# A change to a kernel

A Trainium2 kernel in raw Bass. Each change is traced through the code before it is run; then its result is given, and at the end why.

## The inputs

From the reference program:

~~~python
kernel_name = 'mk_decoder_preln_d4_seqx_r4_7c845e'
~~~

The reference program's inputs, by name, type and shape:

~~~text
x: float32 [16, 128, 256]
ctx_1024: float32 [16, 128, 256]
mask_BxS2_bf1: bool [16, 128]
mask_BxSxS2_bk0: bool [16, 128, 128]
L0_attn_Wq: float32 [256, 256]
L0_attn_Wk: float32 [256, 256]
L0_attn_Wv: float32 [256, 256]
L0_attn_Wp: float32 [256, 256]
L0_attn_bp: float32 [256]
L0_xattn_Wq: float32 [256, 256]
L0_xattn_bq: float32 [256]
L0_xattn_Wk: float32 [256, 256]
L0_xattn_bk: float32 [256]
L0_xattn_Wv: float32 [256, 256]
L0_xattn_bv: float32 [256]
L0_xattn_Wo: float32 [256, 256]
L0_xattn_bo: float32 [256]
L0_ffn_router_w: float32 [8, 256]
L0_ffn_w_gate: float32 [8, 512, 256]
L0_ffn_w_up: float32 [8, 512, 256]
L0_ffn_w_down: float32 [8, 256, 512]
L1_attn_qkv_w: float32 [768, 256]
L1_attn_o_w: float32 [256, 256]
L1_attn_norm1_w: float32 [256]
L1_attn_norm2_w: float32 [256]
L1_attn_in_w: float32 [64, 256]
L1_attn_out_w: float32 [256, 64]
L1_attn_A_log: float32 [64, 16]
L1_attn_Bp_w: float32 [16, 64]
L1_attn_Cp_w: float32 [16, 64]
L1_attn_dt_w: float32 [64, 64]
L1_attn_dt_b: float32 [64]
L1_attn_gate_w: float32 [64, 256]
L1_xattn_Wq: float32 [256, 256]
L1_xattn_Wkv: float32 [512, 256]
L1_xattn_Wo: float32 [256, 256]
L1_xattn_nbias: float32 [1]
L1_ffn_shared_gate: float32 [512, 256]
L1_ffn_shared_up: float32 [512, 256]
L1_ffn_shared_down: float32 [256, 512]
L1_ffn_gate_w: float32 [8, 256, 512]
L1_ffn_up_w: float32 [8, 256, 512]
L1_ffn_down_w: float32 [8, 512, 256]
L1_ffn_router_w: float32 [8, 256]
L1_ffn_routing_bias: float32 [8]
L2_attn_Wq: float32 [256, 1024]
L2_attn_Wk: float32 [256, 1024]
L2_attn_Wv: float32 [256, 1024]
L2_attn_Wo: float32 [1024, 256]
L2_attn_bo: float32 [256]
L2_ffn_W1: float32 [256, 1024]
L2_ffn_b1: float32 [1024]
L2_ffn_quantum_phases: float32 [1024]
L2_ffn_quantum_weights_real: float32 [1024]
L2_ffn_quantum_weights_imag: float32 [1024]
L2_ffn_W2: float32 [1024, 256]
L2_ffn_b2: float32 [256]
L3_attn_Wq: float32 [256, 256]
L3_attn_bq: float32 [256]
L3_attn_Wk: float32 [2, 256, 256]
L3_attn_bk: float32 [2, 256]
L3_attn_Wv: float32 [2, 256, 256]
L3_attn_bv: float32 [2, 256]
L3_attn_Wo: float32 [256, 256]
L3_attn_bo: float32 [256]
L3_attn_ln_g: float32 [256]
L3_attn_ln_b: float32 [256]
L3_xattn_Wq: float32 [256, 1024]
L3_xattn_Wk: float32 [256, 1024]
L3_xattn_Wv: float32 [256, 1024]
L3_xattn_Wk_ip: float32 [256, 1024]
L3_xattn_Wv_ip: float32 [256, 1024]
L3_xattn_Wk_ap: float32 [256, 1024]
L3_xattn_Wv_ap: float32 [256, 1024]
L3_xattn_Wo: float32 [1024, 256]
L3_xattn_bo: float32 [256]
L3_xattn_rel_k: float32 [33, 64]
L3_xattn_rel_v: float32 [33, 64]
L3_xattn_alpha: float32 []
L3_xattn_beta: float32 []
L3_ffn_W1: float32 [1024, 256]
L3_ffn_b1: float32 [1024]
L3_ffn_W2: float32 [256, 1024]
L3_ffn_b2: float32 [256]
~~~

## The kernel

This version passes the check below. Parts that the changes do not touch are left out, as marked.

~~~python
from contextlib import ExitStack
import numpy as np
import concourse.bass as bass
from concourse import mybir
ALU = mybir.AluOpType
ACT = mybir.ActivationFunctionType
AX = mybir.AxisListType
F32 = mybir.dt.float32
BF16 = mybir.dt.bfloat16
F32R = mybir.dt.float32r
U8 = mybir.dt.uint8
U32 = mybir.dt.uint32
P = 128
NB = 16
D = 256
DC = D // P
H = 16
HD = D // H
HC = H // DC
GB = 4
NG = NB // GB
GT = GB * P
# ... lines 23 to 25 left out
        self.eng, self.sem, self.n, self.base = eng, sem, 0, None
    def sig(self, ins):
        self.n += 1
        ins.then_inc(self.sem, 1)
        return ins
    def wait(self):
        self.eng.wait_ge(self.sem, self.n if self.base is None else self.base + self.n)
    def do(self, ins):
        self.sig(ins)
        self.wait()
    def enter(self, var, per, start=0):
        self.before, self.per, self.n = self.n, per, 0
# ... lines 38 to 47 left out
    def sb(self, name, shape, dt=F32):
        return self.ctx.enter_context(self.nc.sbuf_tensor(f"{self.tag}_{name}", shape, dt))
    def ps(self, name, shape, dt=F32):
        return self.ctx.enter_context(self.nc.psum_tensor(f"{self.tag}_{name}", shape, dt))
    def sem(self, name):
        self.sems.append(self.nc.alloc_semaphore(name=f"{self.tag}_{name}"))
        return self.sems[-1]
# ... lines 55 to 63 left out
def all_row_stats(nc, dve, step, G, st6, batches=range(NB), rows=None):
    rows = G.x if rows is None else rows
    for b in batches:
        ins = nc.vector.bn_stats(out=st6[:, b * 6:(b + 1) * 6], in_=rows[:, b * D:(b + 1) * D])
    step.do(ins)
    for b in batches:
        ins = nc.vector.bn_aggr(out=G.mv[:, b * 2:b * 2 + 2], in_=st6[:, b * 6:(b + 1) * 6])
# ... lines 71 to 94 left out
    G.ready[tag] = L
    G.ahead = G.ahead + L.loads
# ... lines 97 to 100 left out
        held, G.held = G.held[::-1], []
        R.close(*held)
def means(G):
    return G.mv[:, :].rearrange("p (b k) -> p k b", k=2)[:, 0, :]
def variances(G):
    return G.mv[:, :].rearrange("p (b k) -> p k b", k=2)[:, 1, :]
def setup(nc, G, A):
    R = Region(nc, "setup")
    s_load, s_step, s_pool, s_zero = [R.sem(f"x{g}_loaded") for g in range(NG)], R.sem("dve_step"), R.sem("pool_step"), R.sem("zeros_ready")
# ... lines 110 to 112 left out
    def _(sp):
        for g in range(NG):
            sp.dma_start(G.x[:, g * GB * D:(g + 1) * GB * D].rearrange("p (b d) -> p b d", b=GB),
                         A["x"][g * GB:(g + 1) * GB].rearrange("b p d -> p b d")).then_inc(s_load[g], 16)
        for dst, src, sem in G.ahead:
# ... lines 118 to 124 stand in the diff
    def _(pool):
        step = Step(pool, s_pool)
        nc.gpsimd.memset(G.zeros[:, :], 0.0).then_inc(s_zero, 1)
        step.sig(nc.gpsimd.memset(G.ident[:, :], 0.0))
        step.sig(nc.gpsimd.memset(G.triu[:, :], 1.0))
# ... lines 130 to 133 left out
        step.sig(nc.gpsimd.affine_select(out=G.ident[:, :], in_=G.ident[:, :], compare_op=ALU.not_equal, fill=1.0,
                                         base=0, pattern=[[-1, P]], channel_multiplier=1))
        step.sig(nc.gpsimd.affine_select(out=G.triu[:, :], in_=G.triu[:, :], compare_op=ALU.is_ge, fill=0.0,
                                         base=0, pattern=[[1, P]], channel_multiplier=-1))
        step.sig(nc.gpsimd.affine_select(out=G.neg_upper[:, :], in_=G.neg_upper[:, :], compare_op=ALU.is_ge,
                                         fill=-1e30, base=0, pattern=[[-1, P]], channel_multiplier=1))
        step.do(nc.gpsimd.affine_select(out=G.headmask[:, :], in_=G.headmask[:, :], compare_op=ALU.is_ge, fill=0.0,
                                        base=0, pattern=[[-HD, HC]], channel_multiplier=1))
        step.do(nc.gpsimd.affine_select(out=G.headmask[:, :], in_=G.headmask[:, :], compare_op=ALU.is_ge, fill=0.0,
                                        base=HD - 1, pattern=[[HD, HC]], channel_multiplier=-1))
# ... lines 144 to 146 left out
        step = Step(dve, s_step)
# ... lines 148 to 152 left out
    R = Region(nc, "finish")
# ... lines 154 to 165 left out
def transposed_attention(nc, G, A, tag, kind, w, cross=False, out_bias=False):
    relu2 = kind == "relu2"
    early = tag in G.ready
    L = G.ready.pop(tag) if early else attention_loads(nc, G, A, tag)
# ... lines 170 to 174 left out
    G.ahead = []
    R = Region(nc, tag)
    rstd, std, nmr = R.sb("rstd", [P, NB]), R.sb("std", [P, NB]), R.sb("minus_mean", [P, NB])
    st6 = R.sb("st6", [P, 6 * NB])
    mask2, ones2, den_eps = R.sb("mask2", [P, 2]), R.sb("ones2", [P, 64]), R.sb("den_eps", [P, 1])
    xn, xnT = ([R.sb(f"{n}{i}", [P, D]) for i in range(2)] for n in ("xn", "xnT"))
    qk, bd = ([R.sb(f"{n}{i}", [P, 2 * D]) for i in range(2)] for n in ("qk", "bd"))
    V = [R.sb(f"V{i}", [P, 2 * D]) for i in range(4)]
# ... lines 183 to 198 left out
    o_done, den_ready, oT_ready, y_done, biased, x_ready = (R.sem(n) for n in (
        "o_done", "den_ready", "oT_ready", "y_done", "x_biased", "x_ready"))
# ... lines 201 to 208 left out
        for dst, src, sem in loads:
# ... lines 210 to 213 left out
    def _(pool):
        step = Step(pool, p_step)
# ... lines 216 to 235 left out
        def mask_b(b):
            pool.wait_ge(pb_raw, b + 1)
            half = PTb[b % 2][:, :].rearrange("p (h t) -> p h t", h=8)
            nc.gpsimd.tensor_tensor(half, half, G.triu[:, :].unsqueeze(1).to_broadcast([P, 8, P]), ALU.mult).then_inc(pb_ready, 1)
# ... lines 240 to 252 left out
    def _(pe):
# ... lines 254 to 293 left out
        def weigh_values(b):
# ... lines 295 to 299 left out
            for part in range(2):
                for c in range(DC):
                    for e in range(2):
                        for r in range(4):
                            h = 8 * c + 2 * r + e
                            pos = heads(c, r) + e
                            PT = PTa[b % 2] if r < 2 else PTb[b % 2]
# ... lines 307 to 331 left out
    def _(act):
# ... lines 333 to 369 left out
        def square(b, half):
            act.wait_ge((pa_raw, pb_raw)[half], b + 1)
            PT = (PTa, PTb)[half][b % 2][:, :]
# ... lines 373 to 396 left out
    def _(dve):
        step = Step(dve, s_step)
        def normalise(b):
            if b >= 2:
                dve.wait_ge(xt_done, b - 1)
            nc.vector.tensor_scalar(xn[b % 2][:, :], G.x[:, b * D:(b + 1) * D], G.mv[:, b * 2:b * 2 + 1], rstd[:, b:b + 1],
                                    ALU.subtract, ALU.mult).then_inc(xn_ready, 1)
# ... lines 404 to 406 left out
        nc.vector.scalar_tensor_tensor(nmr[:, :], means(G), -1.0, rstd[:, :], ALU.mult, ALU.mult).then_inc(rstd_ready, 1)
# ... lines 408 to 422 left out
        def take_scores(b, half):
# ... lines 424 to 431 left out
            else:
                nc.vector.tensor_tensor(P3, S3, G.triu[:, :].unsqueeze(1).to_broadcast([P, 8, P]), ALU.mult).then_inc(pa_ready, 1)
# ... lines 434 to 470 left out
def softmax_attention(nc, G, A, tag, kind, w, normed="layer", cross=False, biased=False, out_bias=False, saved=None, ahead=()):
    masked = kind == "masked"
    early = tag in G.ready
    L = G.ready.pop(tag) if early else attention_loads(nc, G, A, tag[:3])
    wq, wk, wv, wo = (L.t[n] for n in ("Wq", "Wk", "Wv", "Wo"))
    loads, loaded, NL = ([] if early else L.loads) + G.ahead, L.loaded, L.count()
    G.ahead = []
# ... lines 478 to 480 left out
        G.ahead = []
    R = Region(nc, tag)
    st6 = R.sb("st6", [P, 6 * NB])
    mask2 = R.sb("mask2", [P, 2])
    xn, xnT, oT = ([R.sb(f"{n}{i}", [P, D]) for i in range(2)] for n in ("xn", "xnT", "oT"))
    qk, bd = ([R.sb(f"{n}{i}", [P, 2 * D]) for i in range(2)] for n in ("qk", "bd"))
    NV = 5
    V = [R.sb(f"V{i}", [P, 2 * D]) for i in range(NV)]
    Pn, PT = ([R.sb(f"{n}{i}", [P, H * P]) for i in range(2)] for n in ("Pn", "PT"))
    nmx, den, rden = ([R.sb(f"{n}{i}", [P, H]) for i in range(2)] for n in ("nmx", "den", "rden"))
    if normed == "layer":
        rstd, std = R.sb("rstd", [P, NB]), R.sb("std", [P, NB])
    else:
        nw, std, rstd = L.t["norm"], R.sb("std", [P, NB]), R.sb("rstd", [P, NB])
# ... lines 495 to 504 left out
    zeroed, masks_ready, std_ready, weights_ready = (R.sem(n) for n in ("values_zeroed", "masks_ready", "std_ready", "weights_ready"))
# ... lines 506 to 510 left out
    o_done, oT_ready, y_done, x_biased, x_ready = (R.sem(n) for n in ("o_done", "oT_ready", "y_done", "x_biased", "x_ready"))
# ... lines 512 to 518 left out
        for dst, src, sem in loads:
# ... lines 520 to 522 left out
    def _(pool):
        step = Step(pool, p_step)
        for i in range(NV):
            nc.gpsimd.memset(V[i][:, :], 0.0).then_inc(zeroed, 1)
# ... lines 527 to 556 left out
    def _(pe):
        pe.wait_ge(loaded, NL)
        pe.wait_ge(zeroed, NV)
# ... lines 560 to 725 left out
    def _(dve):
        step = Step(dve, s_step)
        step.do(nc.vector.tensor_reduce(mask2[:, :], two_heads(G), AX.X, ALU.add))
        step.do(nc.vector.tensor_scalar(mask2[:, :], mask2[:, :], scale, None, ALU.mult))
        def normalise_layer(b):
            dve.wait_ge(saved_ready, b // GB + 1)
            xb = G.x[:, b * D:(b + 1) * D]
            nc.vector.tensor_scalar(xb, xb, G.mv[:, b * 2:b * 2 + 1], rstd[:, b:b + 1], ALU.subtract, ALU.mult).then_inc(layer_ready, 1)
        def normalise(b):
# ... lines 735 to 737 left out
            if normed == "layer":
                nc.vector.tensor_scalar(xn[b % 2][:, :], xb, G.mv[:, b * 2:b * 2 + 1], rstd[:, b:b + 1],
                                        ALU.subtract, ALU.mult).then_inc(xn_ready, 1)
            else:
                dve.wait_ge(layer_ready, b + 1)
                nc.vector.tensor_scalar(xn[b % 2][:, :], xb, G.rrms[:, b:b + 1], None, ALU.mult).then_inc(xn_ready, 1)
# ... lines 744 to 747 left out
        if normed == "rms":
            step.do(nc.vector.tensor_tensor(ms[:, :], variances(G), rstd[:, :], ALU.mult))
            nc.vector.tensor_tensor(ms[:, :], ms[:, :], rstd[:, :], ALU.mult).then_inc(ms_ready, 1)
# ... lines 751 to 757 left out
        dve.wait_ge(zeroed, NV)
# ... lines 759 to 795 left out
        def maxima(b, r):
            dve.wait_ge(s_done, b + 1)
            nc.vector.tensor_reduce(nmx[b % 2][:, 4 * r:4 * r + 4], psS[:, r * 512:(r + 1) * 512].rearrange("p (h k) -> p h k", h=4),
                                    AX.X, ALU.max, negate=True).then_inc(max_ready, 1)
# ... lines 800 to 863 left out
def normalised_transpose(nc, G, tag, xT, router=None, logits=None, router_bias=None, loads=(), loaded=None):
    T, NPAIR, NBUF = NB * P, NB // 2, 4
    R = Region(nc, tag)
    rstd, std = R.sb("rstd", [P, NB]), R.sb("std", [P, NB])
    xn = [R.sb(f"xn{i}", [P, 2 * D]) for i in range(NBUF)]
    psX = [R.ps(f"psX{i}", [P, 512]) for i in range(NBUF)]
# ... lines 870 to 878 left out
    def _(sp):
# ... lines 880 to 883 left out
        for dst, src, *own in loads:
            sp.dma_start(dst, src).then_inc(own[0] if own else loaded, 16)
# ... lines 886 to 888 left out
    def _(dve):
        dve.wait_ge(std_ready, 1)
        nc.vector.reciprocal(rstd[:, :], std[:, :]).then_inc(rstd_ready, 1)
# ... lines 892 to 931 left out
    def _(act):
        nc.scalar.activation(std[:, :], variances(G), ACT.Sqrt, bias=G.neg1e5[:, 0:1]).then_inc(std_ready, 1)
        for n in range(NPAIR):
            act.wait_ge(xt_done, n + 1)
            nc.scalar.activation(xT[:, :].rearrange("p (c n) -> p c n", c=DC)[:, :, n * 2 * P:(n + 1) * 2 * P],
                                 psX[n % NBUF][:, :].rearrange("p (c t) -> p c t", c=DC), ACT.Copy).then_inc(xT_ready, 1)
    R.close()
SEG = (77, 16, 35)
# ... lines 940 to 942 left out
IN3 = H * 64
SEG_ROWS = [sum(SEG[:s]) * NB for s in range(3)]
KEY_UNITS = [(s, j) for s in range(3) for j in range(IN3 // P)]
VALUE_TILES = [(s, r0, min(P, NB * SEG[s] - r0)) for s in range(3) for r0 in range(0, NB * SEG[s], P)]
E, F = 8, 512
FC = F // P
WE = 2 * DC * F + FC * D
NT = (2 * NB * P - E) // P + E
def experts(nc, G, A, tag, softmax_router, shared, keys=False, values=()):
    NS = NB if shared else 0
    n_experts = E + (1 if shared else 0)
# ... lines 954 to 960 stand in the diff
    rb = R.sb("rb", [P, E]) if tag + "_rbias" in A else None
    rstd, std = R.sb("rstd", [P, NB]), R.sb("std", [P, NB])
    prob, t1, t2, oh1, oh2, hot, slot, first, counts = (R.sb(n, [P, NB * E]) for n in (
        "prob", "t1", "t2", "oh1", "oh2", "hot", "slot", "first", "counts"))
    m1, m2, key, w1, w2, s1, s2 = (R.sb(n, [P, NB]) for n in ("m1", "m2", "key", "w1", "w2", "s1", "s2"))
    row1, row2 = R.sb("row1", [P, NB], U32), R.sb("row2", [P, NB], U32)
    order, tiles, ends, base = (R.sb(n, [P, E]) for n in ("order", "tiles", "ends", "base"))
    cum, full, past_end = R.sb("cum", [P, 64]), R.sb("full", [P, E * NB]), R.sb("past_end", [P, NT * (E - 1)])
# ... lines 969 to 1006 stand in the diff
        vw_loaded, vv_done, vv_taken = (R.sem(n) for n in ("value_weights_loaded", "values_done", "values_taken"))
        vv_stored = [R.sem(f"values{i}_stored") for i in range(2)]
    block = R.block()
    NR = 16 * (2 if rb is not None else 1)
    NALL = NS + NT
    @block.sync
    def _(sp):
# ... lines 1014 to 1016 left out
        if keys:
            for s, n in enumerate(("", "_ip", "_ap")):
                sp.dma_start(wk[s][:, :], A["l3x_Wk" + n]).then_inc(kw_loaded, 16)
        if shared:
            sp.dma_start(W[:, E * WE:(E + 1) * WE], A[tag + "_w"][E]).then_inc(shared_loaded, 16)
        for e in range(E):
            sp.dma_start(W[:, e * WE:(e + 1) * WE], A[tag + "_w"][e]).then_inc(w_loaded, 16)
        def store_keys(n):
            sp.wait_ge(kk_taken, (n + 1) * HU)
            half = G.KD[n // 2].rearrange("p (b h m) -> p b h m", b=GB, h=2)[:, :, n % 2, :]
            sp.dma_start(half, halves[n].rearrange("p (b m) -> p b m", b=GB)).then_inc(kk_stored[n % 2], 16)
        def load_values():
            sp.dma_start(ck[:, :], A["ctx_packed"]).then_inc(vw_loaded, 16)
            for g in values:
                sp.dma_start(wv[g], A["l3x_Wv" + ("", "_ip", "_ap")[g]]).then_inc(vw_loaded, 16)
# ... lines 1032 to 1043 stand in the diff
        if values and not keys:
# ... lines 1045 to 1057 stand in the diff
            for i in range(2):
                sp.wait_ge(kk_stored[i], 16 * NG)
        if values:
            for n, (s, r0, m) in enumerate(value_tiles):
                sp.wait_ge(vv_taken, 2 * (n + 1))
                sp.dma_start(G.VD[SEG_ROWS[s] + r0:SEG_ROWS[s] + r0 + m, :], Vs[n % 2][0:m, :]).then_inc(vv_stored[n % 2], 16)
            for i in range(2):
                sp.wait_ge(vv_stored[i], 16 * ((len(value_tiles) + 1 - i) // 2))
        sp.wait_ge(r_loaded, NR)
        sp.wait_ge(w_loaded, 16 * E)
        if shared:
# ... lines 1069 to 1076 stand in the diff
            nc.gpsimd.memset(order[:, e:e + 1], float(E - e)).then_inc(const_ready, 1)
        nc.gpsimd.memset(onesf[:, :], 1.0).then_inc(const_ready, 1)
# ... lines 1079 to 1099 stand in the diff
        pe.wait_ge(const_ready, E + 3)
        def xT_of(b, c):
            o = (b % NXT) * D + c * P
            return xT[:, o:o + P]
        def transpose_x(b):
            pe.wait_ge(xn_ready, b + 1)
# ... lines 1106 to 1112 stand in the diff
            for c in range(DC):
                ins = nc.tensor.matmul(psR[:, b * E:(b + 1) * E], xT_of(b, c), rw[:, c * E:(c + 1) * E], start=(c == 0), stop=(c == DC - 1))
            ins.then_inc(r_done, 1)
# ... lines 1116 to 1120 left out
        def count():
            pe.wait_ge(chosen, 1)
            nc.tensor.matmul(psC[:, 0:NB * E], G.triu[:, :], hot[:, :], start=True, stop=True)
            nc.tensor.matmul(psC[:, NB * E:2 * NB * E], onesf[:, :], hot[:, :], start=True, stop=True).then_inc(c_done, 1)
        def transpose_rows(k):
            pe.wait_ge(x_loaded[k % NX], 16 * (k // NX + 1))
# ... lines 1127 to 1130 left out
            ins.then_inc(xt2_done, 1)
# ... lines 1132 to 1137 left out
        def gate(n):
            if n >= NS:
                pe.wait_ge(XT_ready, n - NS + 1)
# ... lines 1141 to 1158 left out
        def down(n):
            pe.wait_ge(hT_ready, n + 1)
            if n >= 1:
                pe.wait_ge(y_ready if n - 1 >= NS else x_ready, n - NS if n - 1 >= NS else n)
# ... lines 1163 to 1189 left out
        if keys:
            for n in range(8, EARLY * HU):
                key_unit(n)
            pe.wait_ge(kk_taken, EARLY * HU)
# ... lines 1194 to 1210 left out
        def banks_free():
            pe.wait_ge(sg_ready, NALL)
            pe.wait_ge(h_ready, NALL)
            pe.wait_ge(hT_ready, NALL)
            pe.wait_ge(XT_ready, NT)
            pe.wait_ge(y_ready, NT)
# ... lines 1217 to 1233 left out
    def _(act):
        nc.scalar.activation(std[:, :], variances(G), ACT.Sqrt, bias=G.neg1e5[:, 0:1]).then_inc(std_ready, 1)
        for b in range(NB):
# ... lines 1237 to 1239 left out
            nc.scalar.activation(xT[:, (b % NXT) * D:(b % NXT + 1) * D], psX[b % 2][:, 0:D], ACT.Copy).then_inc(xT_ready, 1)
# ... lines 1241 to 1252 left out
        def take_rows(k):
            act.wait_ge(xt2_done, k + 1)
            if k >= 2:
                act.wait_ge(u_done, NS + k - 1)
            nc.scalar.activation(XT[k % 2][:, :], psX[k % 2][:, 0:D], ACT.Copy).then_inc(XT_ready, 1)
# ... lines 1258 to 1270 left out
        if keys:
            act.wait_ge(kk_stored[1], 16 * EARLY // 2)
# ... lines 1273 to 1279 left out
        if keys:
            act.wait_ge(y_done, NALL)
            for n in range(EARLY * HU, len(units)):
                take_keys(n)
        if values:
            act.wait_ge(y_done, NALL)
# ... lines 1286 to 1292 left out
    def _(dve):
        step = Step(dve, s_step)
# ... lines 1295 to 1299 left out
        def wide(t):
            return t[:, :].unsqueeze(2).to_broadcast(wide3)
        step.do(nc.vector.memset(cum[:, :], 1.0))
        step.do(nc.vector.tensor_tensor_scan(which[:, :], cum[:, 0:NT], cum[:, 0:NT], -1.0, ALU.mult, ALU.add))
# ... lines 1304 to 1311 stand in the diff
        p3 = by_token(prob)
        if rb is not None:
            step.do(nc.vector.tensor_tensor(p3, logits, rb[:, :].unsqueeze(1).to_broadcast(wide3), ALU.add))
            logits = p3
        if softmax_router:
            step.do(nc.vector.tensor_reduce(m1[:, :], logits, AX.X, ALU.max))
            nc.vector.tensor_tensor(p3, logits, wide(m1), ALU.subtract).then_inc(shifted, 1)
# ... lines 1319 to 1321 left out
        def best(src, mx, hot_):
            tmp = by_token(t1)
            step.do(nc.vector.tensor_reduce(mx[:, :], src, AX.X, ALU.max))
            step.do(nc.vector.tensor_tensor(tmp, src, wide(mx), ALU.is_equal))
            step.do(nc.vector.tensor_tensor(tmp, tmp, order[:, :].unsqueeze(1).to_broadcast(wide3), ALU.mult))
            step.do(nc.vector.tensor_reduce(key[:, :], tmp, AX.X, ALU.max))
# ... lines 1328 to 1365 left out
        step.do(nc.vector.tensor_reduce(which[:, :], past3, AX.X, ALU.add))
        step.do(nc.vector.tensor_scalar(which[:, :], which[:, :], float(WE), None, ALU.mult))
        nc.vector.tensor_copy(offset[:, :], which[:, :]).then_inc(offset_ready, 1)
# ... lines 1369 to 1374 left out
        def take_y(n):
            dve.wait_ge(y_done, n + 1)
            if n < NS:
                xb = G.x[:, n * D:(n + 1) * D]
                nc.vector.tensor_tensor(xb, xb, psY[:, 0:D], ALU.add).then_inc(x_ready, 1)
            else:
                k = n - NS
# ... lines 1382 to 1388 stand in the diff
            elif n == 0:
                product(0)
# ... lines 1391 to 1402 stand in the diff
        step.do(nc.vector.bn_stats(out=st6[:, b * 6:(b + 1) * 6], in_=G.x[:, b * D:(b + 1) * D]))
        for b in range(NB):
            step.sig(nc.vector.bn_aggr(out=G.mv[:, b * 2:b * 2 + 2], in_=st6[:, b * 6:(b + 1) * 6]))
# ... lines 1406 to 1413 left out
def selective_scan(nc, G, A, saved):
# ... lines 1415 to 1417 left out
    L = G.ready.pop("scan")
    inw, gatew, dtw, dtb, outw, alog, nw, bdB, bdC = (L.t[n] for n in ("in", "gate", "dtw", "dtb", "out", "Alog", "norm", "B", "C"))
    loaded, NL = L.loaded, L.count()
# ... lines 1421 to 1426 stand in the diff
    xn, hT, zg, u = ([R.sb(f"{n}{i}", [P, size]) for i in range(2)] for n, size in (
        ("xn", 2 * D), ("hT", 2 * D), ("zg", 2 * P), ("u", ST * P)))
# ... lines 1429 to 1433 left out
    psX, psZ, psY0, psY1 = (R.ps(n, [P, 512]) for n in ("psX", "psZ", "psY0", "psY1"))
# ... lines 1435 to 1437 left out
    zeroed, aexp_ready, am_ready, ms_ready, root_ready, rrms_ready = (R.sem(n) for n in (
        "zeroed", "aexp_ready", "am_ready", "mean_square_ready", "root_ready", "rrms_ready"))
    xn_ready, xT_done, hT_ready, z_done, z_ready, gate_exp, dt_done, v_ready, abs_ready, exp_ready, log_ready = (R.sem(n) for n in (
        "xn_ready", "xT_done", "hT_ready", "z_done", "z_ready", "gate_exp", "dt_done", "v_ready", "abs_ready", "exp_ready", "log_ready"))
    b_done, u_ready, c_done, scanned, weighted, sum_done, yT_ready, y_done, x_ready = (R.sem(n) for n in (
        "b_done", "u_ready", "c_done", "scanned", "weighted", "sum_done", "yT_ready", "y_done", "x_ready"))
# ... lines 1444 to 1450 left out
        return half(t, h).rearrange("p (s t) -> p s t", s=HS)
    @block.sync
# ... lines 1453 to 1458 stand in the diff
        step = Step(pool, p_step)
        nc.gpsimd.memset(ab[:, :], 0.0).then_inc(zeroed, 1)
        nc.gpsimd.memset(ones[:, :], 1.0).then_inc(zeroed, 1)
        pool.wait_ge(zeroed, 2)
        pool.wait_ge(am_ready, 1)
        for p in range(NP2):
# ... lines 1465 to 1470 left out
            step.do(nc.gpsimd.tensor_tensor(ab3, dt[p % 2][:, 1:].unsqueeze(1).to_broadcast([P, HS, P - 1]),
                                            Am[:, HS:].unsqueeze(2).to_broadcast([P, HS, P - 1]), ALU.mult))
            nc.gpsimd.tensor_tensor(ab3, ab3, ones[:, :].unsqueeze(1).to_broadcast([P, HS, P - 1]), ALU.add).then_inc(abar_pool, 1)
# ... lines 1474 to 1543 left out
    def _(act):
# ... lines 1545 to 1557 left out
        for p in range(NP2):
# ... lines 1559 to 1583 left out
            if p == 0:
                act.wait_ge(am_ready, 1)
                act.wait_ge(zeroed, 2)
# ... lines 1587 to 1593 left out
        step = Step(dve, s_step)
# ... lines 1595 to 1667 left out
    R = Region(nc, "l1a")
# ... lines 1669 to 1672 left out
def wide_attention(nc, G, A):
    W = 64
    IN = H * W
# ... lines 1676 to 1678 left out
    R = Region(nc, "l2a")
# ... lines 1680 to 1683 left out
    xn = [R.sb(f"xn{i}", [P, 2 * D]) for i in range(2)]
    xh, xl = ([R.sb(f"{n}{i}", [P, DC * T2], F32R) for i in range(2)] for n in ("x_high", "x_low"))
    qk = [R.sb(f"qk{i}", [P, IC * 2 * T2]) for i in range(2)]
    V = [R.sb(f"V{i}", [P, IN]) for i in range(2)]
# ... lines 1688 to 1690 left out
    rstd, std, st6 = R.sb("rstd", [P, NB]), R.sb("std", [P, NB]), R.sb("st6", [P, 6 * NB])
# ... lines 1692 to 1698 left out
    v_done, v_taken, o_done, oh_ready, ol_ready, y_done, x_ready = (R.sem(n) for n in (
        "v_done", "v_taken", "o_done", "o_high_ready", "o_low_ready", "y_done", "x_ready"))
# ... lines 1701 to 1851 left out
    def _(act):
# ... lines 1853 to 1870 left out
        def exps(b, u):
            act.wait_ge(shifted, 2 * b + u + 1)
            part = Pn[b % 2][:, u * 1024:(u + 1) * 1024]
            nc.scalar.activation(part, part, ACT.Exp, scale=W ** -0.5).then_inc(e_ready, 1)
# ... lines 1875 to 1907 left out
    def _(dve):
        step = Step(dve, s_step)
# ... lines 1910 to 1918 left out
        def rest_of_w(i):
            dve.wait_ge(high_ready, i + 1)
            nc.vector.tensor_tensor(low[names[i]][:, :], wf[i % 2][:, :], high[names[i]][:, :], ALU.subtract).then_inc(low_ready, 1)
        def rest_of_x(p):
# ... lines 1923 to 1926 left out
            nc.vector.tensor_tensor(xl[p % 2][:, :], psB[0][:, :], xh[p % 2][:, :], ALU.subtract).then_inc(xl_ready, 1)
# ... lines 1928 to 1931 left out
        def shift(b, u):
# ... lines 1933 to 1938 left out
            nc.vector.tensor_tensor(Pn[b % 2][:, u * 1024:(u + 1) * 1024].rearrange("p (h t) -> p h t", h=8), S3,
                                    m.unsqueeze(2).to_broadcast([P, 8, P]), ALU.subtract).then_inc(shifted, 1)
# ... lines 1941 to 1996 left out
def memory_attention_and_ffn(nc, G, A):
    SCALE = 0.4 * 0.6
    F = 1024
# ... lines 2000 to 2003 left out
    R = Region(nc, "l2xf")
    ctx = R.sb("ctx", [P, NB * D])
    w1, w2, b2 = R.sb("w1", [P, DC * F]), R.sb("w2", [P, FC * D]), R.sb("b2", [P, D])
# ... lines 2007 to 2010 left out
    xn, xT, Pn, PT = ring("xn", 2, 2 * D), ring("xT", 2, DC * T2), ring("Pn", 2, T2), ring("PT", 2, T2)
# ... lines 2012 to 2015 left out
    std, rstd, om, ostd = R.sb("std", [P, NB]), R.sb("rstd", [P, NB]), R.sb("om", [P, 2 * NB]), R.sb("ostd", [P, NB])
# ... lines 2017 to 2028 left out
    up_done, t_ready, k_ready, f_ready, sin_ready, q_ready, a_ready, y_done, x_ready = (R.sem(n) for n in (
        "up_done", "turns_ready", "rounded", "f_ready", "sin_ready", "q_ready", "act_ready", "y_done", "x_ready"))
# ... lines 2031 to 2052 left out
        for dst, src, sem in G.ahead:
# ... lines 2054 to 2230 left out
        step = Step(dve, s_step)
# ... lines 2232 to 2353 left out
    R = Region(nc, "l3a")
    R.w, R.bias3, R.bias_v = R.sb("w", [P, DC * 5 * D]), R.sb("bias3", [3, 3 * D]), R.sb("bias_v", [P, 2 * D])
    R.wo, R.bo, R.g, R.bt = R.sb("wo", [P, DC * D]), R.sb("bo", [P, D]), R.sb("ln_g", [P, DC]), R.sb("ln_b", [P, DC])
    R.loaded = R.sem("weights_loaded")
    R.loads = [(t[:, :], A["l3a_" + n], R.loaded) for t, n in (
        (R.w, "w"), (R.bias3, "bias3"), (R.bias_v, "bias_v"), (R.wo, "Wo"), (R.bo, "bo"), (R.g, "g"), (R.bt, "b"))]
    R.part = [R.sb(f"part{i}", [3, 3 * D]) for i in range(3)]
    R.partb, R.b3, R.diag = R.sb("partb", [3, 3 * D], BF16), R.sb("b3", [3, 3 * D], BF16), R.sb("diag", [P, P])
    G.l3a, G.ahead = R, R.loads
def add_identity(nc, G, dve, step, i):
    R = G.l3a
# ... lines 2365 to 2370 left out
    R = G.l3a
# ... lines 2372 to 2375 left out
    R = G.l3a
# ... lines 2377 to 2385 left out
def kernel_attention(nc, G, A):
    NH3 = 3 * H
    STATE_SCALE = 1.0 / P ** 2
    R = G.l3a
    w, bias3, bias_v, wo, bo, g, bt = R.w, R.bias3, R.bias_v, R.wo, R.bo, R.g, R.bt
    B = Region(nc, "l3a_b")
    def ring(name, n, cols, dt=F32):
        return [B.sb(f"{name}{i}", [P, cols], dt) for i in range(n)]
    xn, xnT, Fq, V, sq, fn = ring("xn", 3, D), ring("xnT", 2, D), ring("F", 4, 3 * D), ring("V", 5, 2 * D), ring("sq", 2, 3 * D), ring("fn", 2, 3 * D)
    qT, s1, OUT, on, oT = ring("qT", 2, D), ring("s1", 2, D), ring("out", 4, D), ring("on", 2, D), ring("oT", 2, D)
    s0, diag, b3 = B.sb("s0", [P, D]), R.diag, R.b3
    ss = B.sb("ss", [P, NB * NH3])
    std, rstd, om, ostd = B.sb("std", [P, NB]), B.sb("rstd", [P, NB]), B.sb("om", [P, 2 * NB]), B.sb("ostd", [P, NB])
# ... lines 2399 to 2406 left out
    o_done, out_ready, stat_ready, ostd_ready, on_ready, ont_done, oT_ready, y_done, x_ready = (B.sem(n) for n in (
        "o_done", "out_ready", "out_stats_ready", "out_std_ready", "on_ready", "onT_done", "oT_ready", "y_done", "x_ready"))
# ... lines 2409 to 2559 left out
        step = Step(dve, s_step)
# ... lines 2561 to 2648 left out
    R = Region(nc, "l3f_w")
    R.w1q, R.wext, R.wtop, R.sw, R.isw = R.sb("w1q", [P, 2048], BF16), R.sb("wext", [P, 2]), R.sb("wtop", [P, 2]), R.sb("sw", [P, 2]), R.sb("isw", [P, 2])
    R.w = [G.ctxT[:, i * 2048:(i + 1) * 2048] for i in range(2)]
    R.w2q = G.ctxT[:, 0:1024].bitcast(BF16)
    R.loaded, R.wext_ready, R.wtop_ready, R.sw_ready, R.step = (R.sem(n) for n in (
        "loaded", "ranges_ready", "tops_ready", "scales_ready", "pool_step"))
    G.l3f = R
def quantised_ffn(nc, G, A):
    F = 1024
    FC = F // P
    T = NB * P
# ... lines 2660 to 2662 left out
    S = G.l3f
    R = Region(nc, "l3f")
# ... lines 2665 to 2668 left out
    xn = [R.sb(f"xn{i}", [P, 2 * D]) for i in range(2)]
    xr = [R.sb(f"xr{i}", [P, 2 * D]) for i in range(3)]
    std, rstd, big, small = (R.sb(n, [P, NB]) for n in ("std", "rstd", "biggest", "smallest"))
# ... lines 2672 to 2675 left out
    psX, psH, psE, psY = banks[0:2], banks[2:6], banks[6:8], (banks[0:4], banks[4:8])
# ... lines 2677 to 2684 left out
    scaled_by_act, scaled_by_pool, clipped, y_done, x_ready, x_biased = (R.sem(n) for n in (
        "scaled_by_act", "scaled_by_pool", "clipped", "y_done", "x_ready", "x_biased"))
# ... lines 2687 to 2693 left out
        sem = table[n % FC]
# ... lines 2695 to 2845 left out
    def _(dve):
        step = Step(dve, s_step)
# ... lines 2848 to 2853 left out
        for extreme, whole in ((G.xmax, big), (G.xmin, small)):
# ... lines 2855 to 2859 left out
        for whole in (big, small):
# ... lines 2861 to 2927 left out
        def round_h(n):
            dve.wait_ge(clipped, n + 1)
            past(dve, y_done, n // FC - 1)
            nc.vector.tensor_scalar(q8(n), h(n), MAGIC, None, ALU.subtract).then_inc(by_dve, 1)
# ... lines 2932 to 2950 left out
    G.finished = True
def stream_attention(nc, G, A):
    W, IN, T = 64, 1024, NB * P
    IC, HH = IN // P, H // 2
    GB, NG, GT = 8, NB // 8, 8 * P
    xT = G.ctxT
    quantised_weights(nc, G, A)
    S = G.l3f
    R = Region(nc, "l3x")
# ... lines 2960 to 2968 left out
    K, V = [R.sb(f"K{i}", [P, IN]) for i in range(2)], [R.sb(f"V{i}", [P, IN]) for i in range(2)]
# ... lines 2970 to 2982 left out
    t_done, pt_taken, pv_done, ot_taken, w_done, w_taken, y_done, x_ready = (R.sem(n) for n in (
        "pT_done", "pT_taken", "pv_done", "o_taken", "relv_done", "relv_taken", "y_done", "x_ready"))
# ... lines 2985 to 3001 left out
    def _(sp):
        for b in range(NB):
# ... lines 3004 to 3009 left out
            for s in range(3):
                r0 = SEG_ROWS[s] + b * SEG[s]
                sp.dma_start(V[i][SEG0[s]:SEG0[s] + SEG[s], :], G.VD[r0:r0 + SEG[s], :]).then_inc(v_loaded[i], 16)
            if b == GB + 2:
                sp.wait_ge(q_done, 2 * IC * NG)
# ... lines 3015 to 3141 left out
    def _(act):
        act.wait_ge(small_loaded, 48)
        nc.scalar.activation(gates[:, :], gates[:, :], ACT.Tanh).then_inc(gate_ready, 1)
        def exps(g, u):
            n = g * UN + u
            act.wait_ge(shifted, 3 * (n + 1))
            nc.scalar.activation(Pn[n % NP][:, :], Pn[n % NP][:, :], ACT.Exp, scale=W ** -0.5).then_inc(e_ready, 1)
# ... lines 3149 to 3171 left out
    def _(pool):
# ... lines 3173 to 3182 left out
        step = Step(pool, S.step)
        pool.wait_ge(S.wext_ready, 2)
        nc.gpsimd.partition_all_reduce(S.wtop[:, :], S.wext[:, :], P, bass.bass_isa.ReduceOp.max).then_inc(S.wtop_ready, 1)
# ... lines 3186 to 3195 left out
    def _(dve):
        step = Step(dve, s_step)
# ... lines 3198 to 3208 left out
        def subtract(g, u):
# ... lines 3210 to 3217 left out
        def factors(g, u):
# ... lines 3219 to 3222 left out
            for s in range(3):
                nc.vector.tensor_reduce(den[n % 2][:, s * HH:(s + 1) * HH], seg(Pn[n % NP][:, :], s), AX.X, ALU.add).then_inc(den_ready, 1)
            dve.wait_ge(den_ready, 3 * (n + 1))
            step.do(nc.vector.reciprocal(den[n % 2][:, :], den[n % 2][:, :]))
            nc.vector.tensor_tensor(fac[n % 3][:, :].rearrange("p (s h) -> p s h", s=3), den[n % 2][:, :].rearrange("p (s h) -> p s h", s=3),
                                    gate3[:, :].unsqueeze(2).to_broadcast([P, 3, HH]), ALU.mult).then_inc(f_ready, 1)
# ... lines 3229 to 3234 left out
        for g in range(NG):
            take_rel(dve, nc.vector.tensor_copy, g, 1, r1_taken)
            for it in range(-2, UN):
# ... lines 3238 to 3247 left out
                if g == NG - 1 and it in (8, 10):
                    i = (it - 8) // 2
                    dve.wait_ge(S.loaded, 32)
                    nc.vector.tensor_reduce(S.wext[:, i:i + 1], S.w[i], AX.X, ALU.max, apply_absolute_value=True).then_inc(S.wext_ready, 1)
# ... lines 3252 to 3282 left out
    G.ranged = NB
# ... lines 3284 to 3306 left out
    I = {n: np.asarray(a) for n, a in I.items()}
# ... lines 3308 to 3368 left out
def row(a):
# ... lines 3370 to 3397 left out
def program(nc, A):
    G = Shared()
    with ExitStack() as ctx:
        def sb(name, shape, dt=F32):
            return ctx.enter_context(nc.sbuf_tensor(name, shape, dt))
        G.x = sb("x", [P, NB * D])
        G.mv, G.rrms = sb("mean_var", [P, 2 * NB]), sb("rrms", [P, NB])
        G.ctxT = sb("ctxT", [P, DC * NB * P])
        G.ident, G.identb = sb("ident", [P, P]), sb("identb", [P, P], BF16)
        G.triu, G.neg_upper = sb("triu", [P, P]), sb("neg_upper", [P, P], BF16)
        G.headmask = sb("headmask", [P, HC])
        G.neg1e5 = sb("ln_eps", [P, 1])
        G.halves = sb("halves", [P, 1])
# ... lines 3411 to 3419 stand in the diff
        G.context_loaded = nc.alloc_semaphore(name="context_loaded")
        G.ready, G.held, G.ahead = {}, [], []
# ... lines 3422 to 3429 left out
def kernel(**inputs):
# ... lines 3431 to 3434 left out
    A = {n: nc.dram_tensor(f"in_{n}", a.shape, mybir.dt.from_np(a.dtype), kind="ExternalInput").ap()
# ... lines 3436 to 3440 left out
~~~

## The check

Each version is built for the chip and then run in the instruction-level simulator with its race detector on. The run must end, and the outputs must be finite and agree with the reference within bounds. A version can fail by a data race, a semaphore race, a deadlock, NaN or inf, wrong values, a read of memory that it has not written, or a refusal by the build. The simulator fills memory that was never written with NaN and refuses most reads of bytes that still belong to an earlier tile.

## Change 1, to the kernel above

~~~diff
--- before.py
+++ after.py
@@ -118,7 +118,7 @@
             sp.dma_start(dst, src).then_inc(sem, 16)
         sp.dma_start(G.ctxT[:, :], A["ctxT"]).then_inc(G.context_loaded, 16)
         sp.wait_ge(s_zero, 1)
-        sp.dma_start(G.XS.rearrange("(t p) d -> p t d", p=P), G.zeros[:, :].unsqueeze(1).to_broadcast([P, NT, D])).then_inc(G.xs_zeroed, 16)
+        sp.dma_start(G.XS.rearrange("(t p) d -> p t d", p=P), G.zeros[:, :].unsqueeze(1).to_broadcast([P, NT, D + 1])).then_inc(G.xs_zeroed, 16)
         if not G.ahead:
             sp.wait_ge(G.context_loaded, 16)
     @block.gpsimd
@@ -954,7 +954,9 @@
     TK = NB * P
     R = Region(nc, tag)
     W = R.sb("W", [P, n_experts * WE])
-    xn = R.sb("xn", [P, NB * D])
+    D1 = D + 1
+    xn = R.sb("xn", [P, NB * D1])
+    ids = xn[:, :].rearrange("p (b d) -> p b d", d=D1)[:, :, D]
     NXT = NB if shared else 2
     xT = R.sb("xT", [P, NXT * D])
     rw = R.sb("rw", [P, DC * E])
@@ -969,38 +971,40 @@
     which, offset = R.sb("which", [P, NT]), R.sb("offset", [P, NT], mybir.dt.int32)
     onesf = R.sb("ones", [P, P])
     st6 = R.sb("st6", [P, 6 * NB])
-    NX, NY, NG2 = 4, 4, 4
-    rows_in_out = R.sb("rows_in_out", [P, (NX + NY) * D])
-    X, Y = ([rows_in_out[:, (k * NX + i) * D:(k * NX + i + 1) * D] for i in range(n)] for k, n in ((0, NX), (1, NY)))
+    NX, NY = 4, 4
+    rows_in_out = R.sb("rows_in_out", [P, NX * D1 + NY * D])
+    X = [rows_in_out[:, i * D1:(i + 1) * D1] for i in range(NX)]
+    Y = [rows_in_out[:, NX * D1 + i * D:NX * D1 + (i + 1) * D] for i in range(NY)]
+    dest, below = R.sb("dest", [P, NT], U32), R.sb("below", [P, 1])
+    results = W[:, 2 * NB * D * (2 if keys else 1):2 * NB * D * (3 if keys else 2)]
     XT = [R.sb(f"XT{i}", [P, D]) for i in range(2)]
     work = R.sb("work", [P, 4 * F])
     sg, h = ([work[:, (2 * k + i) * F:(2 * k + i + 1) * F] for i in range(2)] for k in range(2))
     hT = [R.sb(f"hT{i}", [P, F]) for i in range(2)]
-    Y1, Y2 = X, Y
     psG, psU, psH, psY = (R.ps(n, [P, 512]) for n in ("psG", "psU", "psH", "psY"))
     psX, psR, psC = [R.ps(f"psX{i}", [P, 512]) for i in range(2)], R.ps("psR", [P, 512]), R.ps("psC", [P, 512])
     r_loaded, w_loaded, shared_loaded = R.sem("router_loaded"), R.sem("weights_loaded"), R.sem("shared_weights_loaded")
     std_ready, xn_ready, xt_done, xT_ready, r_done = (R.sem(n) for n in ("std_ready", "xn_ready", "xT_done", "xT_ready", "router_done"))
     const_ready, shifted, e_ready, chosen, c_done, rows_ready, offset_ready = (R.sem(n) for n in (
         "constants_ready", "logits_shifted", "prob_ready", "chosen", "counts_done", "rows_ready", "offsets_ready"))
-    scattered = R.sem("rows_scattered")
+    scattered, ids_ready, second_ids, dest_ready = [R.sem(f"rows_scattered{i}") for i in range(2)], R.sem("ids_ready"), R.sem("second_ids_ready"), R.sem("destinations_ready")
     x_loaded = [R.sem(f"X{i}_loaded") for i in range(NX)]
     xt2_done, XT_ready = R.sem("XT_done"), R.sem("XT_ready")
     g_done, sg_ready, u_done, h_ready, ht_done, hT_ready, y_done, y_ready, x_ready = (R.sem(n) for n in (
         "gate_done", "silu_ready", "up_done", "h_ready", "hT_done", "hT_ready", "y_done", "y_ready", "x_ready"))
     y_stored = [R.sem(f"Y{i}_stored") for i in range(NY)]
-    gathered = [R.sem(f"Y12_{i}_gathered") for i in range(NG2)]
+    fetched = [R.sem(f"results{g}_fetched") for g in range(NG)]
     s_step = R.sem("dve_step")
     if keys:
         wk = [R.sb(f"wk{s}", [P, DC * IN3]) for s in range(3)]
         HU, EARLY = len(KEY_UNITS) // 2, 2 * (NG - 1)
-        halves = [(rows_in_out[:, :], work[:, :])[n % 2] if n < EARLY else W[:, (n - EARLY) * GB * IN3 // 2:(n - EARLY + 1) * GB * IN3 // 2]
+        halves = [(rows_in_out[:, 0:GB * IN3 // 2], work[:, :])[n % 2] if n < EARLY else W[:, (n - EARLY) * GB * IN3 // 2:(n - EARLY + 1) * GB * IN3 // 2]
                   for n in range(2 * NG)]
         units = [(n, s, j) for n in range(2 * NG) for s, j in KEY_UNITS if j // (IN3 // P // 2) == n % 2]
         kw_loaded, kk_done, kk_taken = R.sem("key_weights_loaded"), R.sem("keys_done"), R.sem("keys_taken")
         kk_stored = [R.sem(f"keys{i}_stored") for i in range(2)]
     if values:
-        ck = W[:, GB * IN3:2 * GB * IN3] if keys else xn
+        ck = W[:, GB * IN3:2 * GB * IN3] if keys else xn[:, 0:NB * D]
         wv = {g: W[:, 2 * GB * IN3:2 * GB * IN3 + DC * IN3] if keys else xT[:, g * DC * IN3:(g + 1) * DC * IN3] for g in values}
         Vs = [W[:, (3 * keys * GB + i) * IN3:(3 * keys * GB + i + 1) * IN3] for i in range(2)]
         value_tiles = [t for t in VALUE_TILES if t[0] in values]
@@ -1032,12 +1036,14 @@
         if keys:
             for n in range(EARLY):
                 store_keys(n)
-        sp.wait_ge(scattered, 16 * 2 * NB)
+        for i in range(2):
+            sp.wait_ge(scattered[i], 16 * NB)
         if keys:
             sp.wait_ge(kk_stored[0], 16 * EARLY // 2)
         def load(k):
             if k >= NX:
                 sp.wait_ge(xt2_done, k - NX + 1)
+                sp.wait_ge(dest_ready, k - NX + 1)
             sp.dma_start(X[k % NX][:, :], G.XS[k * P:(k + 1) * P, :]).then_inc(x_loaded[k % NX], 16)
         for k in range(NX):
             load(k)
@@ -1045,13 +1051,11 @@
             sp.wait_ge(xt_done, NB)
             sp.wait_ge(u_done, NS)
             load_values()
-        for k in range(NT):
-            sp.wait_ge(y_ready, k + 1)
-            sp.dma_start(G.YS[k * P:(k + 1) * P, :], Y[k % NY][:, :]).then_inc(y_stored[k % NY], 16)
-            if k + NX < NT:
-                load(k + NX)
+        for k in range(NX, NT):
+            load(k)
         if keys:
             if values:
+                sp.wait_ge(y_ready, NT)
                 load_values()
             for n in range(EARLY, 2 * NG):
                 store_keys(n)
@@ -1069,8 +1073,8 @@
             sp.wait_ge(shared_loaded, 16)
         for i in range(NX):
             sp.wait_ge(x_loaded[i], 16 * len(range(i, NT, NX)))
-        for i in range(NY):
-            sp.wait_ge(y_stored[i], 16 * len(range(i, NT, NY)))
+        for g in range(NG):
+            sp.wait_ge(fetched[g], 32)
     @block.gpsimd
     def _(pool):
         for e in range(E):
@@ -1079,21 +1083,34 @@
         nc.gpsimd.memset(first[:, :], 1.0).then_inc(const_ready, 1)
         pool.wait_ge(const_ready, E + 2)
         nc.gpsimd.memset(first[:, :].rearrange("p (e b) -> p e b", e=E)[:, :, 0:1], 0.0).then_inc(const_ready, 1)
-        pool.wait_ge(G.xs_zeroed, 16)
+        pool.wait_ge(G.xs_zeroed, 16 * G.zeroed)
         pool.wait_ge(rows_ready, 1)
-        for b in range(NB):
-            for row in (row1, row2):
-                nc.gpsimd.indirect_dma_start(G.XS[:, :], bass.IndirectOffsetOnAxis(row[:, b:b + 1], 0), xn[:, b * D:(b + 1) * D], None)\
-                    .then_inc(scattered, 16)
-        pool.wait_ge(xt2_done, NT)
+        pool.wait_ge(ids_ready, 1)
+        def scatter(row, half):
+            for b in range(half * NB // 2, (half + 1) * NB // 2):
+                nc.gpsimd.indirect_dma_start(G.XS[:, :], bass.IndirectOffsetOnAxis(row[:, b:b + 1], 0), xn[:, b * D1:(b + 1) * D1], None)\
+                    .then_inc(scattered[half], 16)
+        scatter(row1, 0)
+        scatter(row1, 1)
+        for half in range(2):
+            pool.wait_ge(scattered[half], 16 * NB // 2)
+            own = ids[:, half * NB // 2:(half + 1) * NB // 2]
+            nc.gpsimd.tensor_scalar(own, own, float(TK), 1.0, ALU.add, ALU.mult).then_inc(second_ids, 1)
+            pool.wait_ge(second_ids, half + 1)
+            scatter(row2, half)
+        for k in range(NT):
+            pool.wait_ge(y_ready, k + 1)
+            pool.wait_ge(dest_ready, k + 1)
+            nc.gpsimd.indirect_dma_start(G.YT[:, :], bass.IndirectOffsetOnAxis(dest[:, k:k + 1], 0), Y[k % NY][:, :], None)\
+                .then_inc(y_stored[k % NY], 16)
         for i in range(NY):
             pool.wait_ge(y_stored[i], 16 * len(range(i, NT, NY)))
-        for b in range(NB):
-            if b >= NG2:
-                pool.wait_ge(x_ready, NS + 2 * (b - NG2 + 1))
-            for row, Yg in ((row1, Y1), (row2, Y2)):
-                nc.gpsimd.indirect_dma_start(Yg[b % NG2][:, :], None, G.YS[:, :], bass.IndirectOffsetOnAxis(row[:, b:b + 1], 0))\
-                    .then_inc(gathered[b % NG2], 16)
+        for g in range(NG):
+            for i in range(2):
+                r0 = 1 + i * TK + g * GT
+                o = (2 * g + i) * GB * D
+                nc.gpsimd.dma_start(results[:, o:o + GB * D].rearrange("p (b d) -> p b d", d=D),
+                                    G.YT[r0:r0 + GT, :].rearrange("(b p) d -> p b d", p=P)).then_inc(fetched[g], 16)
     @block.tensor
     def _(pe):
         pe.wait_ge(r_loaded, NR)
@@ -1106,7 +1123,7 @@
             if b >= 2:
                 pe.wait_ge(xT_ready, b - 1)
             for c in range(DC):
-                ins = nc.tensor.transpose(psX[b % 2][:, c * P:(c + 1) * P], xn[:, b * D + c * P:b * D + (c + 1) * P], G.ident[:, :])
+                ins = nc.tensor.transpose(psX[b % 2][:, c * P:(c + 1) * P], xn[:, b * D1 + c * P:b * D1 + (c + 1) * P], G.ident[:, :])
             ins.then_inc(xt_done, 1)
         def route(b):
             pe.wait_ge(xT_ready, b + 1)
@@ -1304,8 +1321,12 @@
         dve.wait_ge(std_ready, 1)
         step.do(nc.vector.reciprocal(rstd[:, :], std[:, :]))
         for b in range(NB):
-            nc.vector.tensor_scalar(xn[:, b * D:(b + 1) * D], G.x[:, b * D:(b + 1) * D], G.mv[:, 2 * b:2 * b + 1], rstd[:, b:b + 1],
+            nc.vector.tensor_scalar(xn[:, b * D1:b * D1 + D], G.x[:, b * D:(b + 1) * D], G.mv[:, 2 * b:2 * b + 1], rstd[:, b:b + 1],
                                     ALU.subtract, ALU.mult).then_inc(xn_ready, 1)
+        step.sig(nc.vector.tensor_reduce(below[:, :], G.triu[:, :], AX.X, ALU.add))
+        step.do(nc.vector.tensor_scalar(key[:, :], which[:, 0:NB], float(P), float(P + 1), ALU.mult, ALU.add))
+        nc.vector.tensor_scalar(ids, key[:, :], below[:, 0:1], None, ALU.subtract).then_inc(ids_ready, 1)
+        dve.wait_ge(ids_ready, 1)
         dve.wait_ge(const_ready, E + 3)
         dve.wait_ge(r_done, NB)
         logits = psR[:, 0:NB * E].rearrange("p (b e) -> p b e", e=E)
@@ -1382,7 +1403,14 @@
                 if k >= NY:
                     dve.wait_ge(y_stored[k % NY], 16 * (k // NY))
                 nc.vector.tensor_copy(Y[k % NY][:, :], psY[:, 0:D]).then_inc(y_ready, 1)
+        def destinations(k):
+            dve.wait_ge(x_loaded[k % NX], 16 * (k // NX + 1))
+            nc.vector.tensor_copy(dest[:, k:k + 1], X[k % NX][:, D:D1]).then_inc(dest_ready, 1)
+        for k in range(max(0, 2 - NS)):
+            destinations(k)
         for n in range(NALL + 1):
+            if NS <= n + 2 < NALL:
+                destinations(n + 2 - NS)
             if n >= 1 and n < NALL:
                 product(n)
                 take_y(n - 1)
@@ -1391,12 +1419,14 @@
             else:
                 take_y(n - 1)
         for b in range(NB):
-            dve.wait_ge(gathered[b % NG2], 32 * (b // NG2 + 1))
+            g, t = divmod(b, GB)
+            dve.wait_ge(fetched[g], 32)
             xb = G.x[:, b * D:(b + 1) * D]
-            for i, (w, Yg) in enumerate(((w1, Y1), (w2, Y2))):
+            for i, w in enumerate((w1, w2)):
+                y = results[:, ((2 * g + i) * GB + t) * D:((2 * g + i) * GB + t + 1) * D]
                 if NS + 2 * b + i > 0:
                     dve.wait_ge(x_ready, NS + 2 * b + i)
-                nc.vector.scalar_tensor_tensor(xb, Yg[b % NG2][:, :], w[:, b:b + 1], xb, ALU.mult, ALU.add).then_inc(x_ready, 1)
+                nc.vector.scalar_tensor_tensor(xb, y, w[:, b:b + 1], xb, ALU.mult, ALU.add).then_inc(x_ready, 1)
             if b >= 1:
                 step.sig(nc.vector.bn_stats(out=st6[:, (b - 1) * 6:b * 6], in_=G.x[:, (b - 1) * D:b * D]))
         dve.wait_ge(x_ready, NS + 2 * NB)
@@ -1421,6 +1451,7 @@
     if G.next == "l1x":
         load_early(nc, G, "l1x", attention_loads(nc, G, A, "l1x"))
     loads, G.ahead = G.ahead, []
+    G.zeroed += 1
     R = Region(nc, "scan")
     Am = R.sb("Am", [P, ST])
     ms, rt, eps = R.sb("ms", [P, NB]), R.sb("rt", [P, NB]), R.sb("eps", [P, 1])
@@ -1453,6 +1484,7 @@
     def _(sp):
         for dst, src, sem in loads:
             sp.dma_start(dst, src).then_inc(sem, 16)
+        sp.dma_start(G.XS.rearrange("(t p) d -> p t d", p=P), G.zeros[:, :].unsqueeze(1).to_broadcast([P, NT, D + 1])).then_inc(G.xs_zeroed, 16)
         sp.wait_ge(loaded, NL)
     @block.gpsimd
     def _(pool):
@@ -3411,9 +3443,9 @@
         G.pad = sb("pad", [1, 16])
         G.xmax, G.xmin, G.ranged, G.finished = sb("token_max", [P, NB]), sb("token_min", [P, NB]), 0, False
         G.ones_row = sb("ones_row", [1, P])
-        G.zeros = sb("zeros", [P, D])
-        G.XS = nc.dram_tensor("rows_by_expert", (NT * P, D), F32, kind="Internal").ap()
-        G.YS = nc.dram_tensor("results_by_expert", (NT * P, D), F32, kind="Internal").ap()
+        G.zeros, G.zeroed = sb("zeros", [P, D + 1]), 1
+        G.XS = nc.dram_tensor("rows_by_expert", (NT * P, D + 1), F32, kind="Internal").ap()
+        G.YT = nc.dram_tensor("results_by_token", (1 + 2 * NB * P, D), F32, kind="Internal").ap()
         G.xs_zeroed = nc.alloc_semaphore(name="xs_zeroed")
         G.KD = nc.dram_tensor("keys", (4, P, 4 * H * 64), F32, kind="Internal").ap()
         G.VD = nc.dram_tensor("values", (NB * P, H * 64), F32, kind="Internal").ap()
~~~

### Trace

1. The diff, in order.
- Setup: the zero fill of `G.XS` becomes D+1 = 257 wide.
- `experts` buffers: `xn` becomes 16 × 257 wide with a view `ids` on column 256 of each block. `X` slots are 257 wide and `Y` slots 256. `dest` and `below` are new, and `results` is a slice of `W`.
- Semaphores: `scattered` becomes a pair; `ids_ready`, `second_ids`, `dest_ready` and `fetched` are new; `gathered` goes.
- `halves` and `ck` are re-sliced.
- sync: waits for both `scattered`, `load` also waits on `dest_ready`, the YS store loop goes, and the ending waits on `fetched`.
- gpsimd: scatter in halves, ids raised by TK, indirect scatter of Y into `G.YT`, then eight plain fetches.
- tensor: transposes use stride D1.
- vector: ids are built, `destinations(k)` is added, and the final sum reads `results`.
- `selective_scan`: `G.zeroed += 1` and a second zero fill. Program: `G.zeros`, `G.XS` and `G.YT` resized.

2. Id values. `which` is a scan from -1 over ones, so it holds 0, 1, 2, and so on. `key` = 128b + 129. `G.triu` keeps j ≥ p, so `below` = 128 - p. `ids` = 128b + 129 - 128 + p = 128b + p + 1, covering 1..2048. The gpsimd `tensor_scalar` adds `float(TK)` = 2048 and multiplies by 1, giving 2049..4096. `G.YT` has 1 + 4096 rows, so every index is in bounds and exact in fp32. `below` is signalled and `key` is followed by `step.do`, which waits for both; `ids` reads them afterwards. `key` is reused by `best` only after `dve.wait_ge(ids_ready, 1)`.

3. Scatter counts. `scatter(row1, 0)` and `scatter(row1, 1)` each add 8 × 16 = 128. Does the raise of ids overtake a scatter still reading the old ids? `pool.wait_ge(scattered[half], 16 * NB // 2)` waits for 128, and row2's increments on that semaphore are issued only after it, so only row1's DMAs can meet it. `second_ids` is waited for before the row2 scatter, which suits the Trainium skill's warning that Q7 program order is not completion. The total per half is 256, which sync awaits as `16 * NB`. While half 1 is raised, the row2 scatter of half 0 reads blocks 0..7 and the raise writes blocks 8..15: disjoint.

4. Do the ids writes touch what TensorE reads? Transposes read `b * D1 + c * P` for 128 columns, so offsets 0..255 of each block. The id is at offset 256. The bytes are disjoint, so no order is needed.

5. Zero fill. Padding rows need id 0 on the second use too, or stale ids would overwrite good results. `selective_scan` refills and raises `G.zeroed` to 2; a later `experts` waits for `16 * G.zeroed` = 32. `xs_zeroed` is allocated outside any Region. The first `experts` waits for 16 before the refill is issued, and it drains its X loads through `x_loaded[i]` at its end. The order of the calls is in left-out lines. `memset(G.zeros[:, :], 0.0)` covers the widened tile.

6. X slots. `load(k)` for k ≥ 4 waits for `xt2_done` ≥ k-3 and `dest_ready` ≥ k-3, so both readers of slot k%4 have finished. NT = (4096-8)//128 + 8 = 39. `destinations(k)` waits for `x_loaded[k % NX]` at 16 × (k//4 + 1): 16 for k = 0..3, 32 for k = 4, 160 for k = 38. Loads of one slot cannot be in flight together, so no count is shared.

7. Can VectorE and sync wait on each other? With NS = 0, destinations 0 and 1 come first, then trip n does destination n+2. Trip 2 needs load 4, which needs destination 0 and transpose 0. Trip 20 needs load 22, which needs `dest_ready` ≥ 19 and `xt2_done` ≥ 19; both concern tiles up to 18, before the current product. Trip 36 does the last, 38. With NS = 16, destination 0 comes at n = 14, after routing. For values without keys, sync first awaits `u_done` ≥ NS; destination 4 comes at n = 18, and up of tile 15 does not need it. No cycle appears.

8. Y slots. VectorE writes Y[k%4] for k ≥ 4 after `y_stored[k % NY]` ≥ 16 × (k//4). The scatter waits for `y_ready` ≥ k+1 and `dest_ready` ≥ k+1. For k = 4 the awaited 16 comes from scatter 0; for k = 38, 9 × 16 = 144 from scatters 2..34. Each slot has one DMA in flight. `dest` is written as uint32 by `tensor_copy` before `dest_ready`. The index and source are in SBUF, legal for a gpsimd DMA.

9. Row 0 of `G.YT`. Padding is 4992 - 4096 = 896 rows, all with id 0, in several tiles. Do scatters collide there? Yes: within one DMA many rows name index 0, and scatter k+1 is issued without waiting for scatter k. The Trainium skill warns that one duplicate's write lands, and that DMAs through one engine are unordered. So row 0 has an undefined winner. Fetches begin at `r0 = 1 + i * TK + g * GT` ≥ 1, so row 0 is never read and no value depends on it. Whether the race detector resolves indirect row addresses is not shown. The passing code's 32 scatters each name all of `G.XS[:, :]` with no order between them, so whole-tensor tracking would already have flagged those; tracking of actual rows would flag row 0. This stays open as a risk for B.

10. Fetch. Every real row 1..4096 is written once, by the token's first or second slot. gpsimd waits for all `y_stored`, then issues two fetches per g: 512 rows each, [P, 4, 256] into 1024 columns. The largest offset is 7 × 1024, ending at 8192, the slice's width. `fetched[g]` reaches 32, awaited by VectorE and sync.

11. Does `results` overlap live data in `W`? WE = 2048 + 1024 = 3072, so eight experts take 24576 columns. Without keys the slice is 8192..16384; `Vs` takes 0..2048, `wv` is in `xT` and `ck` in `xn`. With keys it is 16384..24576; late halves take 0..4096, `ck` 4096..8192, `wv` 8192..10240, `Vs` 12288..14336. All disjoint. Expert reads of W end before the last `y_done`, which precedes `y_ready`, `y_stored` and the fetch.

12. Removed waits. The old store loop on sync implied `y_ready` ≥ NT before `load_values` under keys; `sp.wait_ge(y_ready, NT)` restores it. In the branch without keys, `ck` overwrites `xn` after both `scattered` waits and `xt_done`. `rows_in_out` is 1028 + 1024 = 2052 columns; early halves use 2048, and X loads follow the `kk_stored[0]` wait. Y writes follow X loads through the matmul chain.

13. Space: xn +64 bytes, rows_in_out +16, `dest` 156, `below` 4, `zeros` 4: 244 bytes per partition. The total cannot be formed, since early-loaded regions are left out.

14. Weighing: ids, counts, slots and reuse of `W` all close. The riskiest new access is the scatter into `G.YT`, whose colliding row 0 is kept harmless in value by `r0 = 1 + i * TK + g * GT`. The leading alternative is a report of that row as a data race; small growth in space comes next. The forecast is a pass, with that reservation.

Verdict before the run: it passes the check (chance of passing: 66 in 100).

### Result

The version failed with a data race.

~~~text
RaceCondition: Single-core race (core 0)
WRITE(results_by_token) without proper synchronization with prior op WRITE(results_by_token) that updates l0f_Y3_stored to 80, but this WRITE only waited on l0f_Y3_stored >= 64. Both are SDMA packets (numbered per (queue, engine) ring, over the whole run, in the order their producers registered them): prior is packets on SWDGE queue 0 (qPoolDynamic) engines 8,9,10,11,12,13,14,15 (#51 on engine 0); current is packets on SWDGE queue 0 (qPoolDynamic) engines 0,1,2,3,4,5,6,7,8,9,10,11,12,13,14,15 (#54 on engine 0): the two DMAs spray these bytes over their engines differently (or the simulator doe [cut]
Prior Instruction I-5233 :  PL DMACopy out=[dt.float32@results_by_token_set:[[256, 4097], [1, 256]]] in=[dt.float32@l0f_rows_in_out_set+1796:[[2052, 128], [1, 256]], dt.uint32@l0f_dest_set+19:[[39, 128], [1, 1]], R[Pool_last_index_5231]] queue=qPoolDynamic mode=Copy oob_is_err=True cce_op=AluOpType.bypass single_packet=False ant_dge_precooked=False  update:S[l0f_Y3_stored]+=16
Current Instruction I-5248 :  PL DMACopy out=[dt.float32@results_by_token_set:[[256, 4097], [1, 256]]] in=[dt.float32@l0f_rows_in_out_set+1540:[[2052, 128], [1, 256]], dt.uint32@l0f_dest_set+22:[[39, 128], [1, 1]], R[Pool_last_index_5246]] queue=qPoolDynamic mode=Copy oob_is_err=True cce_op=AluOpType.bypass single_packet=False ant_dge_precooked=False  update:S[l0f_Y2_stored]+=16
~~~

## Trying a fix

Step 9 found this: padding rows of different scatters share row 0 of `G.YT`. The prior write is scatter 19 (`l0f_dest_set+19`, `l0f_Y3_stored` to 80), the current one scatter 22 (`+22`). Reuse of Y slots orders only scatters four apart; each scatter needs its predecessor's completion.

~~~diff
--- before.py
+++ after.py
@@ -1102,4 +1102,6 @@
             pool.wait_ge(y_ready, k + 1)
             pool.wait_ge(dest_ready, k + 1)
+            if k >= 1:
+                pool.wait_ge(y_stored[(k - 1) % NY], 16 * ((k - 1) // NY + 1))
             nc.gpsimd.indirect_dma_start(G.YT[:, :], bass.IndirectOffsetOnAxis(dest[:, k:k + 1], 0), Y[k % NY][:, :], None)\
                 .then_inc(y_stored[k % NY], 16)
~~~

Scatter 22 now waits for `y_stored[1]` at 96, and the chain back through scatter 20 covers `y_stored[3]` at 80. The next increment of each awaited semaphore comes from scatter k + 3, issued later, so counts stay exact and no cycle forms. Duplicates inside one scatter remain; the message names two instructions, although scatter 19 already repeated row 0 over eight engines. A fault in the fetches or the second zero fill may still be hidden. Chance of passing: 82 in 100.

The patched version passed the check.

The run confirms that ordering each results scatter behind its predecessor removes the report; the patched version was not run on a chip. The wait cures the unordered pair but adds more order than needed: scatters of tiles without padding lose their overlap too. "each scatter needs its predecessor's completion" is too strong, since distinct targets for padding rows would also do. Rows of one scatter that repeat index 0 stay unordered among themselves; the check accepted them here, and row 0 is never read. The run does not test the fetches or the second zero fill alone.

## Why change 1 failed

Writes of two different DMAs to the same bytes must be ordered, even where nobody reads the bytes. The rule comes from the message; the Trainium skill's DMA page agrees that such DMAs are unordered without a wait on a completion semaphore. Before the change, each result tile was stored to its own rows, `G.YS[k * P:(k + 1) * P, :]`, so stores in flight together could not meet.

On a chip the overwritten row is never read: fetches begin at `r0 = 1 + i * TK + g * GT`. Only the checker objects on that account; not run.

The trace in hindsight. Step 9 found the place and then let it go: "row 0 is never read and no value depends on it". The check fails on an unordered pair of writes from two DMAs whether or not anything reads the bytes, so harmlessness in value closes nothing. The step's own inference gave two branches: tracking of whole tensors or of actual rows. The passing code's `G.XS[:, :]` scatters, unordered among themselves yet accepted, spoke against the first and left the second, under which two padding tiles in flight could conflict. Step 14 nevertheless ranked it as a reservation and forecast a pass.

What showed it: inside the loop `y_stored[k % NY]` is awaited only by VectorE, for the Y slot, and Pool waits for it only after the whole loop. The slot reasoning of step 8 holds, but it covers the source buffer alone; the destination needed the same question. The patched version puts a wait of Pool inside the loop. No second fault showed.

To carry over. When indirect DMAs scatter unused rows to a common dummy row, check that the DMAs are ordered with each other or that the dummy targets differ; unordered writes of two DMAs to the same bytes count as a race in this check even if nobody reads them.
